# A change to a kernel

A Trainium2 kernel in raw Bass. Each change is traced through the code before it is run; then its result is given, and at the end why.

## The inputs

From the reference program:

~~~python
kernel_name = 'mk_dlrm_tower_d1_rec_r8_7f6306'
~~~

The reference program's inputs, by name, type and shape:

~~~text
r_dense_features: float32 [512, 128]
ids: int32 [512, 26]
tbl_0: float32 [125000, 128]
tbl_1: float32 [1000, 128]
tbl_2: float32 [12500, 128]
tbl_3: float32 [12500, 128]
tbl_4: float32 [12500, 128]
tbl_5: float32 [1250, 128]
tbl_6: float32 [1000, 128]
tbl_7: float32 [12500, 128]
tbl_8: float32 [12500, 128]
tbl_9: float32 [1250, 128]
tbl_10: float32 [12500, 128]
tbl_11: float32 [12500, 128]
tbl_12: float32 [1250, 128]
tbl_13: float32 [12500, 128]
tbl_14: float32 [1000, 128]
tbl_15: float32 [1250, 128]
tbl_16: float32 [1250, 128]
tbl_17: float32 [1250, 128]
tbl_18: float32 [1000, 128]
tbl_19: float32 [1000, 128]
tbl_20: float32 [1000, 128]
tbl_21: float32 [1000, 128]
tbl_22: float32 [1000, 128]
tbl_23: float32 [1250, 128]
tbl_24: float32 [1250, 128]
tbl_25: float32 [1250, 128]
W_top1: float32 [607, 512]
b_top1: float32 [512]
W_top2: float32 [512, 256]
b_top2: float32 [256]
W_top3: float32 [256, 1]
~~~

## The kernel

This version passes the check below.

~~~python
from contextlib import ExitStack
import concourse.bass as bass
from concourse import mybir
F32 = mybir.dt.float32
I32 = mybir.dt.int32
U32 = mybir.dt.uint32
F32R = mybir.dt.float32r
ALU = mybir.AluOpType
ACT = mybir.ActivationFunctionType
P = 128
B = 512
D = 128
F = 26
N = F + 1
TILES = B // P
H1, H2 = 512, 256
QUAD = 32
QUADS = P // QUAD
BLOCKS = P // QUADS
CHUNKS = 4
REPEAT = 5
ROWS = N + REPEAT
UNDER = [(0, 11, 5, ROWS), (1, 2, 1, ROWS), (2, 6, 1, ROWS), (3, 22, 1, ROWS)]
OVER = [(0, 1, 5, 7), (1, 12, 1, 15), (2, 17, 1, 21), (3, 7, 1, 10)]
TABLE_ROWS = [125000, 1000, 12500, 12500, 12500, 1250, 1000, 12500, 12500, 1250, 12500, 12500, 1250,
              12500, 1000, 1250, 1250, 1250, 1000, 1000, 1000, 1000, 1000, 1250, 1250, 1250]
LOOKED_UP = 10
TP = 125
SPREAD = 112
by_size = sorted(range(F), key=lambda f: TABLE_ROWS[f])
LOOKUPS = by_size[:LOOKED_UP]
GATHERED = by_size[LOOKED_UP:]
LAST = LOOKED_UP - 1
HALVED = LOOKED_UP - 2
DENSE_SLOT = REPEAT
GATHERED_SLOTS = list(range(DENSE_SLOT + 1, DENSE_SLOT + 1 + len(GATHERED)))
LOOKED_UP_SLOTS = [n for n in range(N) if n != DENSE_SLOT and n not in GATHERED_SLOTS]
SLOT_TABLE = [None] * N
for n, f in list(zip(GATHERED_SLOTS, GATHERED)) + list(zip(LOOKED_UP_SLOTS, LOOKUPS)):
    SLOT_TABLE[n] = f
NBLK = [TABLE_ROWS[f] // TP for f in LOOKUPS]
MAX_BLOCKS = max(NBLK)
SIZES = sorted(set(NBLK))
RAW = 3
PARTS = 2
HOT = 22
PER_COMPARE = 4
FIRST_COMPARE = 2
SUMS = 2
IDS = 3
FIRST_HOT = [sum(NBLK[:j]) for j in range(LOOKED_UP)]
BY_SCALAR = [2 if j < LAST else 3 for j in range(LOOKED_UP)]
BY_VECTOR = [n - m for n, m in zip(NBLK, BY_SCALAR)]
assert all(TABLE_ROWS[f] % TP == 0 for f in LOOKUPS)
PER_GROUP = 4
GROUPS = [GATHERED_SLOTS[a:a + PER_GROUP] for a in range(0, len(GATHERED), PER_GROUP)]
NG = len(GROUPS)
TURNS = [(t, g) for t in range(TILES) for g in range(NG)]
def runs(slots):
    out = []
    for i, n in enumerate(slots):
        if i and n == slots[i - 1] + 1:
            out[-1][2] = n + 1
        else:
            out.append([i, n, n + 1])
    return out
QUARTERS = H1 // P
WIDE = 2 * QUAD
BANKS = 4
RUN = BLOCKS // BANKS
PAIRS = P // 2
KEEP = 2
AHEAD = 3
WEIGHTS_AFTER = LAST
TURN_AFTER = [1, 2, 3, 4, 5, 6, 7]
LOOK_TURNS = []
for j in range(HALVED):
    LOOK_TURNS += [("look", j)] + [("turn", n) for n, after in enumerate(TURN_AFTER) if after == j]
    if j == 0:
        LOOK_TURNS += [("dense", 0)]
ONE_BANK = 12
VECTOR_TURNS = [1, 7, 8, 9, 10, 12, 14]
TENSOR_STEPS = LOOK_TURNS + [
    ("look half", 0), ("turn", 7), ("products", 0), ("look half", 1), ("turn", 8), ("turn", 9), ("products", 1),
    ("turn", 10), ("most of layer1", 0), ("turn", 11), ("rest of layer1", 0), ("products", 2), ("turn", 12),
    ("layer2", 0), ("turn", 13), ("layer1", 1), ("turn", 14), ("most of layer1", 2), ("turn", 15),
    ("rest of layer1", 2), ("products", 3), ("layer3", 0), ("layer2", 1), ("layer2", 2), ("last layer1", 3),
    ("layer3", 1), ("layer2", 3), ("layer3", 2), ("layer3", 3),
]
VECTOR_STEPS = [
    ("turn", 7), ("products", 0), ("turn", 8), ("turn", 9), ("weights", 0), ("products", 1), ("turn", 10),
    ("turn", 12), ("products", 2), ("turn", 14), ("products", 3), ("layer2", 3), ("layer3", 0), ("layer3", 1),
    ("layer3", 2), ("layer3", 3),
]
SCALAR_STEPS = [
    ("products", 0), ("look half", 1), ("products", 1), ("turn", 11), ("layer1", 0), ("products", 2), ("turn", 13),
    ("layer2", 0), ("layer1", 1), ("turn", 15), ("layer1", 2), ("products", 3), ("layer2", 1), ("layer2", 2),
    ("layer1", 3), ("layer2", 3),
]
def product_rows():
    held = {}
    for k, m, step, rows in UNDER + OVER:
        for c in range(CHUNKS):
            for n in range(rows):
                held[c, QUAD * k + n] = (n if n < N else n - N, m + c * step)
    where, seen = {}, set()
    for at, (n, m) in sorted(held.items()):
        if n != m and (min(n, m), max(n, m)) not in seen:
            seen.add((min(n, m), max(n, m)))
            where[at] = (n, m)
    assert len(seen) == N * (N - 1) // 2
    return where
def dlrm_tower(nc, dense, idx_rows, ids_look, tables, w1, w2, small, out):
    with ExitStack() as ctx:
        def sb(name, shape, dt=F32):
            return ctx.enter_context(nc.sbuf_tensor(name, shape, dt))
        def psum(name, shape):
            return ctx.enter_context(nc.psum_tensor(name, shape, F32))
        def sem(name):
            return ctx.enter_context(nc.semaphore(name))
        idx = sb("idx", [P, TILES, F], I32)
        dense_rows = sb("dense_rows", [P, TILES, D])
        vecs = sb("vecs", [P, KEEP, NG, PER_GROUP, D])
        vecs_t = sb("vecs_t", [P, TILES, PAIRS, ROWS, 2])
        dense_t = sb("dense_t", [P, TILES, P])
        ident = sb("ident", [P, P])
        w1_sb = sb("w1_sb", [P, 2 + CHUNKS, H1])
        w2_sb = sb("w2_sb", [P, H1 // P, H2])
        small_sb = sb("small_sb", [P, 8])
        b1_col, b2_col, w3_col = small_sb[:, 0:4], small_sb[:, 4:6], small_sb[:, 6:8]
        shared = sb("shared", [P, 2, 2, B])
        prods = shared[:, 0].rearrange("p t (c r) -> p t c r", r=P)
        h1 = shared[:, 1].rearrange("p t (c r) -> p t c r", r=P)
        third = sb("third", [P, 2, B])
        def distance(j, i):
            return shared[0:TP, j % 2, i, :] if i < 2 else third[0:TP, j % 2, :]
        h2 = sb("h2", [P, TILES, H2 // P, P])
        ids_rows = sb("ids_rows", [LOOKED_UP, B], I32)
        ids_rows_f = sb("ids_rows_f", [LOOKED_UP, B], F32R)
        pick = sb("pick", [LOOKED_UP, LOOKED_UP, P], F32R)
        row_of = sb("row_of", [P, len(SIZES), MAX_BLOCKS])
        table = sb("table", [P, RAW, MAX_BLOCKS, D])
        table_hi = sb("table_hi", [P, PARTS, MAX_BLOCKS, D], F32R)
        table_lo = sb("table_lo", [P, PARTS, MAX_BLOCKS, D], F32R)
        one_hot = sb("one_hot", [P, HOT, B], F32R)
        one = sb("one", [P, 1])
        warm = sb("warm", [P, 1])
        y_sb = table[0:1, 0, 0:TILES, :].rearrange("p t d -> p (t d)")
        bank = psum("bank", [P, 2 * BANKS, 512])
        turned = [bank[:, 2 + i, :].rearrange("p (s r) -> p s r", r=P) for i in range(2)]
        gram_cols = bank[:, BANKS:, 0:2 * N * RUN].rearrange("p k (m b) -> p k m b", b=RUN)
        looked_up = [bank[:, j % SUMS, :] for j in range(LOOKED_UP)]
        ids_ps = [bank[:, BANKS + i, :] for i in range(IDS)]
        first_ids_for_act = bank[:, BANKS + IDS, :]
        h1_banks = [bank[:, i, :].rearrange("p (o r) -> p o r", r=P) for i in (1, BANKS + 2, BANKS + 3, 0)]
        def h1_ps(t, o):
            return h1_banks[o][:, 0, :] if t == TILES - 1 else h1_banks[0 if t % 2 else 3][:, o, :]
        def h2_ps(t, o):
            if t == TILES - 1 and o == 1:
                return bank[:, BANKS, 0:P]
            return turned[1][:, o + 2 if t == 2 else o, :]
        y_ps = bank[0:1, 2, :].rearrange("o (t r) -> o t r", r=P)
        last_y_ps = bank[0:1, BANKS + 1, 0:P]
        idx_in = sem("idx_in")
        dense_in = sem("dense_in")
        w_in = sem("w_in")
        row_in = sem("row_in")
        pick_ok = sem("pick_ok")
        row_f_ok = sem("row_f_ok")
        ids_ps_ok = sem("ids_ps_ok")
        dense_ok = sem("dense_ok")
        dense_out = sem("dense_out")
        half_ok = sem("half_ok")
        table_in = [sem(f"table_in{i}") for i in range(RAW)]
        rows_ok = sem("rows_ok")
        hi_ok = sem("hi_ok")
        lo_ok = sem("lo_ok")
        one_ok = sem("one_ok")
        hot_dve = sem("hot_dve")
        hot_act = sem("hot_act")
        distance_ok = sem("distance_ok")
        hot_used = sem("hot_used")
        look_out = sem("look_out")
        gathered = [[sem(f"gathered{t}_{g}") for g in range(NG)] for t in range(TILES)]
        ident_zero = sem("ident_zero")
        ident_ok = sem("ident_ok")
        w_dense_ok = sem("w_dense_ok")
        turned_ok = sem("turned_ok")
        slots_act = sem("slots_act")
        slots_dve = sem("slots_dve")
        gram_ok = sem("gram_ok")
        half_gram_ok = sem("half_gram_ok")
        prods_dve = sem("prods_dve")
        prods_act = sem("prods_act")
        h1_ok = sem("h1_ok")
        h1_out = sem("h1_out")
        h2_ok = sem("h2_ok")
        h2_out = sem("h2_out")
        h2_dve = sem("h2_dve")
        y_ok = sem("y_ok")
        y_out = sem("y_out")
        stored = sem("stored")
        BY_ENGINE = (QUADS // 2) * (len(UNDER) + len(OVER))
        EARLY = (QUADS // 2) * len(UNDER)
        def looked(j):
            return FIRST_HOT[j] + NBLK[j]
        def pieces(n):
            return len(runs(GROUPS[n % NG]))
        def bank_of_turn(n):
            return n % 2 if n < ONE_BANK else 0
        def outs(by_vector, n):
            return sum(pieces(i) for i in range(n + 1) if (i in VECTOR_TURNS) == by_vector)
        def turn_is_out(engine, n):
            if n in VECTOR_TURNS:
                engine.wait_ge(slots_dve, outs(True, n))
            else:
                engine.wait_ge(slots_act, outs(False, n))
        def tile_is_out(engine, t):
            n = NG * (t + 1) - 1
            engine.wait_ge(slots_dve, outs(True, n))
            engine.wait_ge(slots_act, outs(False, n))
            engine.wait_ge(dense_out, 2)
        def load_table(engine, j):
            f = LOOKUPS[j]
            rows = tables[f].rearrange("(p c) d -> p c d", p=TP)
            if j >= RAW:
                engine.wait_ge(lo_ok, j - RAW + 1)
            for a, b in [(0, SPREAD), (SPREAD, TP)]:
                engine.dma_start(table[a:b, j % RAW, 0:NBLK[j], :], rows[a:b]).then_inc(table_in[j % RAW], 16)
        def copy_slots(engine, copy, done, n):
            t, g = TURNS[n]
            engine.wait_ge(turned_ok, n + 1)
            slots = GROUPS[g]
            src = turned[bank_of_turn(n)].rearrange("d s (r x) -> d s r x", x=2)
            for i, a, b in runs(slots):
                copy(vecs_t[:, t, :, a:b, :].rearrange("d r s x -> d s r x"), src[:, i:i + b - a]).then_inc(done, 1)
        def move_products(copy, t, q, part, banks):
            k, m, step, rows = part
            g, x = q // 2, q % 2
            m += x * N
            at = WIDE * x + QUAD * g
            src = gram_cols[QUAD * q:QUAD * q + rows, banks, m:m + (CHUNKS - 1) * step + 1:step, :]
            dst = prods[QUAD * k:QUAD * k + rows, t % 2, :, at + RUN * banks.start:at + RUN * banks.stop]
            return copy(dst.rearrange("p c (k b) -> p c k b", b=RUN), src.rearrange("p k c b -> p c k b"))
        def copy_products(engine, copy, done, t, quads):
            whole = slice(0, BANKS)
            first = BY_ENGINE * t
            if t >= 2:
                engine.wait_ge(h1_ok, QUARTERS * (t - 1))
            if t == TILES - 1:
                engine.wait_ge(half_gram_ok, 1)
                for q in quads:
                    for part in UNDER:
                        move_products(copy, t, q, part, slice(0, BANKS // 2)).then_inc(done, 1)
                first += EARLY
                whole = slice(BANKS // 2, BANKS)
            engine.wait_ge(gram_ok, t + 1)
            for q in quads:
                for part in UNDER:
                    move_products(copy, t, q, part, whole).then_inc(done, 1)
            for i, q in enumerate(quads):
                for n, part in enumerate(OVER):
                    engine.wait_ge(done, first + len(UNDER) * i + n + 1)
                    move_products(copy, t, q, part, slice(0, BANKS)).then_inc(done, 1)
        def copied(t):
            return BY_ENGINE * (t + 1) + (EARLY if t == TILES - 1 else 0)
        block = ctx.enter_context(nc.Block())
        @block.sync
        def _(sp):
            sp.dma_start(idx[:], idx_rows).then_inc(idx_in, 16)
            load_table(sp, 0)
            load_table(sp, 1)
            sp.dma_start(dense_rows[:], dense).then_inc(dense_in, 16)
            load_table(sp, 2)
            for j in range(3, LOOKED_UP):
                load_table(sp, j)
                if j == WEIGHTS_AFTER:
                    sp.dma_start(w1_sb[:], w1).then_inc(w_in, 16)
                    sp.dma_start(w2_sb[:], w2).then_inc(w_in, 16)
                    sp.dma_start(small_sb[:], small).then_inc(w_in, 16)
            sp.wait_ge(y_out, TILES)
            sp.dma_start(out.rearrange("b o -> o b"), y_sb).then_inc(stored, 16)
            sp.wait_ge(stored, 16)
        @block.gpsimd
        def _(pool):
            def gather(t, g):
                n = NG * t + g
                if n > AHEAD:
                    pool.wait_ge(turned_ok, n - AHEAD)
                for i, s in enumerate(GROUPS[g]):
                    f = SLOT_TABLE[s]
                    nc.gpsimd.indirect_dma_start(
                        out=vecs[:, t % KEEP, g, i, :], out_offset=None, in_=tables[f],
                        in_offset=bass.IndirectOffsetOnAxis(
                            ap=idx[:, t, f:f + 1].bitcast(U32), axis=0),
                    ).then_inc(gathered[t][g], 16)
            nc.gpsimd.memset(ident[:], 0.0).then_inc(ident_zero, 1)
            pool.wait_ge(ident_zero, 1)
            nc.gpsimd.affine_select(out=ident[:], in_=ident[:], compare_op=ALU.not_equal, fill=1.0, base=0,
                                    pattern=[[-1, P]], channel_multiplier=1).then_inc(ident_ok, 1)
            for i, nb in enumerate(SIZES):
                nc.gpsimd.iota(row_of[:, i, 0:nb], pattern=[[1, nb]], base=0, channel_multiplier=nb,
                               allow_small_or_imprecise_dtypes=True).then_inc(rows_ok, 1)
            pool.wait_ge(idx_in, 16)
            for t, g in TURNS:
                gather(t, g)
        @block.tensor
        def _(pe):
            def pairs_copied(t):
                pe.wait_ge(prods_dve, copied(t))
                pe.wait_ge(prods_act, copied(t))
            def quarter1_dense(t, o):
                nc.tensor.matmul(h1_ps(t, o), w1_sb[:, 0, o * P:(o + 1) * P], dense_t[:, t, :], start=True, stop=False)
            def quarter1_pairs(t, o):
                for c in range(CHUNKS):
                    mm = nc.tensor.matmul(h1_ps(t, o), w1_sb[:, 2 + c, o * P:(o + 1) * P], prods[:, t % 2, c, :],
                                          start=False, stop=(c == CHUNKS - 1))
                mm.then_inc(h1_ok, 1)
            def mlp1(t, quarters):
                for o in quarters:
                    if o == 0:
                        pairs_copied(t)
                        if t == 0:
                            pe.wait_ge(w_in, 48)
                            pe.wait_ge(w_dense_ok, 1)
                            pe.wait_ge(look_out, LOOKED_UP + SUMS)
                        else:
                            pe.wait_ge(h1_out, QUARTERS * (t - 1))
                    quarter1_dense(t, o)
                    quarter1_pairs(t, o)
            def mlp1_last():
                t = TILES - 1
                pe.wait_ge(h1_out, QUARTERS * (t - 1))
                quarter1_dense(t, 0)
                pairs_copied(t)
                quarter1_pairs(t, 0)
                for o in range(1, QUARTERS):
                    if o == QUARTERS - 1:
                        pe.wait_ge(h1_out, QUARTERS * t)
                    quarter1_dense(t, o)
                    quarter1_pairs(t, o)
            def mlp2(t):
                if t == 0:
                    turn_is_out(pe, ONE_BANK - 1)
                elif t != 2:
                    pe.wait_ge(h2_out, 2 * t)
                order = [(c, o) for c in range(QUARTERS) for o in range(2)] if t == TILES - 1 else \
                    [(c, o) for o in range(2) for c in range(QUARTERS)]
                for c, o in order:
                    if o == 0:
                        pe.wait_ge(h1_out, QUARTERS * t + c + 1)
                    mm = nc.tensor.matmul(h2_ps(t, o), w2_sb[:, c, o * P:(o + 1) * P], h1[:, t % 2, c, :],
                                          start=(c == 0), stop=(c == QUARTERS - 1))
                    if c == QUARTERS - 1:
                        mm.then_inc(h2_ok, 1)
            def mlp3(t):
                if t == 0:
                    turn_is_out(pe, len(TURNS) - 1)
                if t == TILES - 1:
                    pe.wait_ge(h2_dve, 1)
                    pe.wait_ge(h2_out, 2 * t + 1)
                else:
                    pe.wait_ge(h2_out, 2 * t + 2)
                to = last_y_ps if t == TILES - 1 else y_ps[:, t, :]
                for c in range(H2 // P):
                    mm = nc.tensor.matmul(to, w3_col[:, c:c + 1], h2[:, t, c, :], start=(c == 0),
                                          stop=(c == H2 // P - 1))
                mm.then_inc(y_ok, 1)
            def turn_dense():
                pe.wait_ge(ident_ok, 1)
                pe.wait_ge(dense_in, 16)
                for t in range(TILES):
                    mm = nc.tensor.transpose(turned[1][:, t, :], dense_rows[:, t, :], ident[:])
                mm.then_inc(dense_ok, 1)
            def turn(n):
                t, g = TURNS[n]
                pe.wait_ge(gathered[t][g], 16 * PER_GROUP)
                if n == 1:
                    pe.wait_ge(dense_out, 2)
                if n >= 2:
                    turn_is_out(pe, n - 1 if n > ONE_BANK else n - 2)
                for i in range(PER_GROUP):
                    mm = nc.tensor.transpose(turned[bank_of_turn(n)][:, i, :], vecs[:, t % KEEP, g, i, :], ident[:])
                mm.then_inc(turned_ok, 1)
            def spread_ids(j, to):
                nc.tensor.matmul(to, pick[:, j, :], ids_rows_f[:], start=True, stop=True).then_inc(ids_ps_ok, 1)
            def spread_first_ids():
                pe.wait_ge(pick_ok, 1)
                pe.wait_ge(row_f_ok, 1)
                spread_ids(0, ids_ps[0])
                spread_ids(0, first_ids_for_act)
                spread_ids(1, ids_ps[1])
            def spread_next_ids(j):
                if j == 0:
                    spread_ids(2, ids_ps[2])
                if j + IDS < LOOKED_UP:
                    pe.wait_ge(hot_dve, sum(BY_VECTOR[:j + 1]))
                    pe.wait_ge(distance_ok, sum(BY_SCALAR[:j + 1]))
                    spread_ids(j + IDS, ids_ps[j % IDS])
            def look_up(j):
                if j >= SUMS:
                    pe.wait_ge(look_out, j - SUMS + 1)
                pe.wait_ge(hi_ok, j + 1)
                for c in range(NBLK[j]):
                    k = FIRST_HOT[j] + c
                    if c < BY_VECTOR[j]:
                        pe.wait_ge(hot_dve, sum(BY_VECTOR[:j]) + c + 1)
                    else:
                        pe.wait_ge(hot_act, sum(BY_SCALAR[:j]) + c - BY_VECTOR[j] + 1)
                    nc.tensor.matmul(looked_up[j], table_hi[0:TP, j % PARTS, c, :], one_hot[0:TP, k % HOT, :],
                                     start=(c == 0), stop=False)
                spread_next_ids(j)
                pe.wait_ge(lo_ok, j + 1)
                for c in range(NBLK[j]):
                    k = FIRST_HOT[j] + c
                    nc.tensor.matmul(looked_up[j], table_lo[0:TP, j % PARTS, c, :], one_hot[0:TP, k % HOT, :],
                                     start=False, stop=(c == NBLK[j] - 1)).then_inc(hot_used, 1)
            def look_up_half(j, h):
                samples = slice(B // 2 * h, B // 2 * (h + 1))
                sums = looked_up[j][:, 0:B // 2]
                pe.wait_ge(look_out, j - SUMS + 1 + h * SUMS)
                if h == 0:
                    pe.wait_ge(hi_ok, j + 1)
                    if j == LAST:
                        pe.wait_ge(lo_ok, j + 1)
                parts = [(c, part) for c in range(NBLK[j]) for part in range(2)] if j == LAST else \
                    [(c, part) for part in range(2) for c in range(NBLK[j])]
                for n, (c, part) in enumerate(parts):
                    k = FIRST_HOT[j] + c
                    if h == 0 and part == 0 and c < BY_VECTOR[j]:
                        pe.wait_ge(hot_dve, sum(BY_VECTOR[:j]) + c + 1)
                    elif h == 0 and part == 0:
                        pe.wait_ge(hot_act, sum(BY_SCALAR[:j]) + c - BY_VECTOR[j] + 1)
                    elif h == 0 and c == 0:
                        pe.wait_ge(lo_ok, j + 1)
                    table_part = (table_hi, table_lo)[part]
                    mm = nc.tensor.matmul(sums, table_part[0:TP, j % PARTS, c, :], one_hot[0:TP, k % HOT, samples],
                                          start=(n == 0), stop=(n == len(parts) - 1))
                mm.then_inc(half_ok, 1)
            def products(t):
                tile_is_out(pe, t)
                pe.wait_ge(look_out, LOOKED_UP + SUMS * (t // 2))
                if t >= 1:
                    pe.wait_ge(prods_dve, BY_ENGINE * t)
                    pe.wait_ge(prods_act, BY_ENGINE * t)
                for b in range(BLOCKS):
                    for g in range(P // WIDE):
                        first = BLOCKS * g + b // 2 * 2
                        both = vecs_t[:, t, first:first + 2, :, b % 2]
                        mm = nc.tensor.matmul(gram_cols[WIDE * g:WIDE * (g + 1), b // RUN, :, b % RUN],
                                              both.rearrange("p x s -> p (x s)"), both[:, :, 0:N],
                                              start=True, stop=True)
                    if t == TILES - 1 and b == BLOCKS // 2 - 1:
                        mm.then_inc(half_gram_ok, 1)
                mm.then_inc(gram_ok, 1)
            spread_first_ids()
            for step, i in TENSOR_STEPS:
                if step == "turn":
                    turn(i)
                elif step == "dense":
                    turn_dense()
                elif step == "look":
                    look_up(i)
                elif step == "look half":
                    for j in range(HALVED, LOOKED_UP):
                        look_up_half(j, i)
                elif step == "products":
                    products(i)
                elif step == "layer1":
                    mlp1(i, range(QUARTERS))
                elif step == "most of layer1":
                    mlp1(i, range(QUARTERS - 1))
                elif step == "rest of layer1":
                    mlp1(i, range(QUARTERS - 1, QUARTERS))
                elif step == "last layer1":
                    mlp1_last()
                elif step == "layer2":
                    mlp2(i)
                else:
                    mlp3(i)
        @block.vector
        def _(dve):
            def copy_y(t):
                dve.wait_ge(y_ok, TILES if t == TILES - 1 else TILES - 1)
                y = y_sb[:, t * P:(t + 1) * P].rearrange("o (b x y) -> o x b y", x=2, y=2)
                y_from = last_y_ps if t == TILES - 1 else y_ps[:, t, :]
                nc.vector.tensor_copy(y, y_from.rearrange("o (x b y) -> o x b y", x=2, y=2)).then_inc(y_out, 1)
            def last_relu2():
                t, o = TILES - 1, 1
                dve.wait_ge(h2_ok, 2 * t + o + 1)
                nc.vector.tensor_scalar(h2[:, t, o, :], h2_ps(t, o), b2_col[:, o:o + 1], 0.0, ALU.add, ALU.max)\
                    .then_inc(h2_dve, 1)
            def make_one_hot(j):
                dve.wait_ge(ids_ps_ok, j + 2 if j else 1)
                if j:
                    dve.wait_ge(distance_ok, sum(BY_SCALAR[:j + 1]))
                c = 0
                while c < BY_VECTOR[j]:
                    k = FIRST_HOT[j] + c
                    n = min(PER_COMPARE if j else FIRST_COMPARE, BY_VECTOR[j] - c, HOT - k % HOT)
                    if k + n > HOT:
                        dve.wait_ge(hot_used, k + n - HOT)
                    ids = ids_ps[j % IDS][0:TP, :].unsqueeze(1)
                    rows = row_of[0:TP, SIZES.index(NBLK[j]), c:c + n].unsqueeze(2)
                    nc.vector.tensor_tensor(one_hot[0:TP, k % HOT:k % HOT + n, :], ids.to_broadcast([TP, n, B]),
                                            rows.to_broadcast([TP, n, B]), ALU.is_equal).then_inc(hot_dve, n)
                    c += n
                    if j == LAST and c == PER_COMPARE:
                        split_table(j)
            def split_table(j):
                dve.wait_ge(hi_ok, j + 1)
                if j >= PARTS:
                    dve.wait_ge(hot_used, looked(j - PARTS))
                nc.vector.tensor_tensor(table_lo[0:TP, j % PARTS, 0:NBLK[j], :], table[0:TP, j % RAW, 0:NBLK[j], :],
                                        table_hi[0:TP, j % PARTS, 0:NBLK[j], :].bitcast(F32),
                                        ALU.subtract).then_inc(lo_ok, 1)
            nc.vector.memset(one[:], 1.0).then_inc(one_ok, 1)
            dve.wait_ge(ident_ok, 1)
            nc.vector.tensor_copy(pick[:], ident[0:LOOKED_UP, 0:LOOKED_UP].unsqueeze(2).to_broadcast(
                [LOOKED_UP, LOOKED_UP, P])).then_inc(pick_ok, 1)
            dve.wait_ge(rows_ok, len(SIZES))
            for j in range(LOOKED_UP):
                make_one_hot(j)
                for n, after in enumerate(TURN_AFTER):
                    if after == j - 2 and n in VECTOR_TURNS:
                        copy_slots(dve, nc.vector.tensor_copy, slots_dve, n)
                if j < LAST:
                    split_table(j)
            for step, i in VECTOR_STEPS:
                if step == "turn":
                    copy_slots(dve, nc.vector.tensor_copy, slots_dve, i)
                elif step == "products":
                    copy_products(dve, nc.vector.tensor_copy, prods_dve, i, [0, 1])
                elif step == "weights":
                    dve.wait_ge(w_in, 48)
                    nc.vector.tensor_tensor(w1_sb[:, 0, :], w1_sb[:, 0, :], w1_sb[:, 1, :], ALU.add)\
                        .then_inc(w_dense_ok, 1)
                elif step == "layer2":
                    last_relu2()
                else:
                    copy_y(i)
        @block.scalar
        def _(act):
            def relu1(t):
                if t == 0:
                    act.wait_ge(w_in, 48)
                if t >= 2:
                    act.wait_ge(h2_ok, 2 * (t - 1))
                if t < TILES - 1:
                    act.wait_ge(h1_ok, QUARTERS * (t + 1))
                for o in range(QUARTERS):
                    if t == TILES - 1:
                        act.wait_ge(h1_ok, QUARTERS * t + o + 1)
                    nc.scalar.activation(h1[:, t % 2, o, :], h1_ps(t, o), ACT.Relu,
                                         bias=b1_col[:, o:o + 1]).then_inc(h1_out, 1)
            def relu2(t):
                halves = 1 if t == TILES - 1 else 2
                act.wait_ge(h2_ok, 6 if t == 1 else 2 * t + halves)
                for o in range(halves):
                    nc.scalar.activation(h2[:, t, o, :], h2_ps(t, o), ACT.Relu,
                                         bias=b2_col[:, o:o + 1]).then_inc(h2_out, 1)
            def table_hi_part(j):
                act.wait_ge(table_in[j % RAW], 32 * (j // RAW + 1))
                if j >= PARTS:
                    act.wait_ge(hot_used, looked(j - PARTS))
                nc.scalar.copy(table_hi[0:TP, j % PARTS, 0:NBLK[j], :], table[0:TP, j % RAW, 0:NBLK[j], :])\
                    .then_inc(hi_ok, 1)
            def move_sums(j, tiles, sums):
                s = LOOKED_UP_SLOTS[j]
                again = s + N if s < REPEAT else s
                slots = vecs_t[:, tiles, :, s:again + 1:N, :].rearrange("p t r s x -> p s (t r) x")
                sums = sums.rearrange("p (s r x) -> p s r x", s=1, x=2)
                nc.scalar.copy(slots, sums.to_broadcast(slots.shape)).then_inc(look_out, 1)
            def slots_of_lookup(j):
                act.wait_ge(hot_used, looked(j))
                move_sums(j, slice(0, TILES), looked_up[j])
            def slots_of_half(j, h):
                act.wait_ge(half_ok, SUMS * h + j - HALVED + 1)
                move_sums(j, slice(TILES // 2 * h, TILES // 2 * (h + 1)), looked_up[j][:, 0:B // 2])
            def copy_dense():
                act.wait_ge(dense_ok, 1)
                slot = vecs_t[:, :, :, DENSE_SLOT:DENSE_SLOT + 1, :].rearrange("p t r s x -> p s (t r) x")
                nc.scalar.copy(slot, turned[1].rearrange("p t (r s x) -> p s (t r) x", s=1, x=2)).then_inc(dense_out, 1)
                nc.scalar.copy(dense_t[:].rearrange("d t (x b y) -> d t x b y", x=2, y=2),
                               turned[1].rearrange("d t (b x y) -> d t x b y", x=2, y=2)).then_inc(dense_out, 1)
            def make_distances(j):
                if j == 0:
                    act.wait_ge(rows_ok, len(SIZES))
                act.wait_ge(ids_ps_ok, j + 2)
                ids = ids_ps[j % IDS] if j else first_ids_for_act
                for i in range(BY_SCALAR[j]):
                    c = BY_VECTOR[j] + i
                    if j >= 2 and i < BY_SCALAR[j - 2]:
                        act.wait_ge(hot_act, sum(BY_SCALAR[:j - 2]) + i + 1)
                    at = row_of[0:TP, SIZES.index(NBLK[j]), c:c + 1]
                    nc.scalar.activation(distance(j, i), ids[0:TP, :], ACT.Square, bias=at,
                                         scale=-1.0).then_inc(distance_ok, 1)
            def make_one_hot_blocks(j):
                for i in range(BY_SCALAR[j]):
                    k = FIRST_HOT[j] + BY_VECTOR[j] + i
                    act.wait_ge(distance_ok, sum(BY_SCALAR[:j]) + i + 1)
                    if k >= HOT:
                        act.wait_ge(hot_used, k - HOT + 1)
                    nc.scalar.activation(one_hot[0:TP, k % HOT, :], distance(j, i), ACT.Relu,
                                         bias=one[0:TP], scale=-1.0).then_inc(hot_act, 1)
            act.dma_start(ids_rows[:], ids_look).then_inc(row_in, 16)
            act.wait_ge(one_ok, 1)
            nc.scalar.activation(warm[:], one[:], ACT.Relu)
            act.wait_ge(row_in, 16)
            nc.scalar.copy(ids_rows_f[:], ids_rows[:]).then_inc(row_f_ok, 1)
            table_hi_part(0)
            make_distances(0)
            make_one_hot_blocks(0)
            make_distances(1)
            table_hi_part(1)
            make_distances(2)
            make_one_hot_blocks(1)
            for j in range(LOOKED_UP):
                if j < HALVED:
                    slots_of_lookup(j)
                else:
                    slots_of_half(j, 0)
                if j + PARTS < LOOKED_UP:
                    table_hi_part(j + PARTS)
                    if j + IDS < LOOKED_UP:
                        make_distances(j + IDS)
                    make_one_hot_blocks(j + PARTS)
                if j == 0:
                    copy_dense()
                for n, after in enumerate(TURN_AFTER):
                    if after == j and n not in VECTOR_TURNS:
                        copy_slots(act, nc.scalar.copy, slots_act, n)
            for step, t in SCALAR_STEPS:
                if step == "turn":
                    copy_slots(act, nc.scalar.copy, slots_act, t)
                elif step == "look half":
                    for j in range(HALVED, LOOKED_UP):
                        slots_of_half(j, t)
                elif step == "products":
                    copy_products(act, nc.scalar.copy, prods_act, t, [2, 3])
                elif step == "layer1":
                    relu1(t)
                else:
                    relu2(t)
def kernel(**inputs):
    import numpy as np
    import concourse.bacc as bacc
    from concourse.bass_utils import run_bass_kernel_spmd
    nc = bacc.Bacc("TRN2", target_bir_lowering=False, num_devices=1)
    arrays = {}
    def given(name, a):
        a = np.ascontiguousarray(a)
        arrays[name] = a
        return nc.dram_tensor(name, a.shape, mybir.dt.from_np(a.dtype), kind="ExternalInput").ap()
    w = np.asarray(inputs["W_top1"])
    w1 = np.zeros((P, 2 + CHUNKS, H1), w.dtype)
    w1[:, 0] = w[0:D]
    w1[:, 1] = w[w.shape[0] - D:]
    number = {}
    for n in range(N):
        for m in range(n + 1, N):
            number[n, m] = len(number)
    feature = [0 if n == DENSE_SLOT else 1 + SLOT_TABLE[n] for n in range(N)]
    for (c, p), pair in product_rows().items():
        w1[p, 2 + c] = w[D + number[tuple(sorted(feature[s] for s in pair))]]
    w2 = np.asarray(inputs["W_top2"]).reshape(H1 // P, P, H2).transpose(1, 0, 2)
    cols = [np.asarray(inputs[k]).reshape(-1, P).T for k in ("b_top1", "b_top2", "W_top3")]
    ids = np.asarray(inputs["ids"])
    dense = given("dense", np.asarray(inputs["r_dense_features"]).reshape(TILES, P, D).transpose(1, 0, 2))
    idx_rows = given("idx_rows", ids.reshape(TILES, P, F).transpose(1, 0, 2))
    ids_look = given("ids_look", ids.T[LOOKUPS].reshape(LOOKED_UP, B))
    tables = [given(f"tbl_{f}", inputs[f"tbl_{f}"]) for f in range(F)]
    w1 = given("w1", w1)
    w2 = given("w2", w2)
    small = given("small", np.concatenate(cols, axis=1))
    out = nc.dram_tensor("y", (B, 1), F32, kind="ExternalOutput").ap()
    dlrm_tower(nc, dense, idx_rows, ids_look, tables, w1, w2, small, out)
    r = run_bass_kernel_spmd(nc, [arrays], core_ids=[0])
    return r.results[0]["y"]
~~~

## The check

Each version is built for the chip and then run in the instruction-level simulator with its race detector on. The run must end, and the outputs must be finite and agree with the reference within bounds. A version can fail by a data race, a semaphore race, a deadlock, NaN or inf, wrong values, a read of memory that it has not written, or a refusal by the build. The simulator fills memory that was never written with NaN and refuses most reads of bytes that still belong to an earlier tile.

## Change 1, to the kernel above

~~~diff
--- before.py
+++ after.py
@@ -71,7 +71,9 @@
 PAIRS = P // 2
 KEEP = 2
 AHEAD = 3
-WEIGHTS_AFTER = LAST
+WEIGHTS_FROM = 6
+W1_PIECES = 2 + CHUNKS
+W2_PIECES = QUARTERS // 2
 TURN_AFTER = [1, 2, 3, 4, 5, 6, 7]
 LOOK_TURNS = []
 for j in range(HALVED):
@@ -274,10 +276,15 @@
             load_table(sp, 2)
             for j in range(3, LOOKED_UP):
                 load_table(sp, j)
-                if j == WEIGHTS_AFTER:
-                    sp.dma_start(w1_sb[:], w1).then_inc(w_in, 16)
-                    sp.dma_start(w2_sb[:], w2).then_inc(w_in, 16)
-                    sp.dma_start(small_sb[:], small).then_inc(w_in, 16)
+            sp.dma_start(small_sb[:], small).then_inc(w_in, 16)
+            for i in range(W1_PIECES + W2_PIECES):
+                t, g = TURNS[WEIGHTS_FROM + i // 2]
+                sp.wait_ge(gathered[t][g], 16 * (2 * (i % 2) + 2))
+                if i < W1_PIECES:
+                    sp.dma_start(w1_sb[:, i, :], w1[:, i, :]).then_inc(w_in, 16)
+                else:
+                    c = 2 * (i - W1_PIECES)
+                    sp.dma_start(w2_sb[:, c:c + 2, :], w2[:, c:c + 2, :]).then_inc(w_in, 16)
             sp.wait_ge(y_out, TILES)
             sp.dma_start(out.rearrange("b o -> o b"), y_sb).then_inc(stored, 16)
             sp.wait_ge(stored, 16)
@@ -321,7 +328,7 @@
                     if o == 0:
                         pairs_copied(t)
                         if t == 0:
-                            pe.wait_ge(w_in, 48)
+                            pe.wait_ge(w_in, 16 * (1 + W1_PIECES + W2_PIECES))
                             pe.wait_ge(w_dense_ok, 1)
                             pe.wait_ge(look_out, LOOKED_UP + SUMS)
                         else:
@@ -532,7 +539,7 @@
                 elif step == "products":
                     copy_products(dve, nc.vector.tensor_copy, prods_dve, i, [0, 1])
                 elif step == "weights":
-                    dve.wait_ge(w_in, 48)
+                    dve.wait_ge(w_in, 16 * (1 + W1_PIECES + W2_PIECES))
                     nc.vector.tensor_tensor(w1_sb[:, 0, :], w1_sb[:, 0, :], w1_sb[:, 1, :], ALU.add)\
                         .then_inc(w_dense_ok, 1)
                 elif step == "layer2":
@@ -543,7 +550,7 @@
         def _(act):
             def relu1(t):
                 if t == 0:
-                    act.wait_ge(w_in, 48)
+                    act.wait_ge(w_in, 16 * (1 + W1_PIECES + W2_PIECES))
                 if t >= 2:
                     act.wait_ge(h2_ok, 2 * (t - 1))
                 if t < TILES - 1:
~~~

### Trace

1. The diff, in order.
- Constants: `WEIGHTS_AFTER` goes. `WEIGHTS_FROM = 6`, `W1_PIECES = 2 + CHUNKS` = 6 and `W2_PIECES = QUARTERS // 2` = 2 arrive.
- Sync block: three whole loads inside the table loop become one `small_sb` load and eight slice loads of `w1_sb` and `w2_sb`. Each slice load follows a wait on `gathered[t][g]`; all increment `w_in`.
- `mlp1`, the vector "weights" step and `relu1`: the `w_in` wait goes from 48 to 16 * (1 + 6 + 2) = 144.

2. Names and definition order. `QUARTERS` = 512 // 128 = 4 is defined above the new constants, and so is `CHUNKS` = 4. `WEIGHTS_AFTER` was read only in the removed `if`. `TURNS` is a module list of 16 pairs, since GATHERED has 26 - 10 = 16 features and `NG` = 4. Nothing is undefined.

3. Do the slices cover the buffers? `w1_sb` is `[P, 2 + CHUNKS, H1]`, so its middle dim is 6, and i = 0..5 writes each plane once. DRAM `w1` has the same shape [128, 6, 512]. For i = 6, c = 0 and planes 0:2 of `w2_sb` are written. For i = 7, c = 2 and planes 2:4 are written. The middle dim of `w2_sb` is H1 // P = 4, so coverage is complete and nothing overlaps. Each slice keeps the partition in dim 0 and contiguous 512-element or 2 x 256-element rows, with fp32 on both sides. These are legal plain loads on the sync queue.

4. Can a reader of weights start early? The increments of `w_in` are 16 for small and 8 x 16 for pieces, 144 in total. The readers wait for exactly the total: `dve.wait_ge(w_in, 16 * (1 + W1_PIECES + W2_PIECES))`, the same on PE at t = 0 and on ACT at t = 0. `b1_col`, `b2_col` and `w3_col` live in `small_sb`. Its load is among the nine, and PE and ACT pass their t = 0 waits before later uses. The in-place add on plane 0 follows the 144 wait, and PE reads plane 0 after `w_dense_ok` >= 1. All nine increments are needed to meet 144, so this wait is unambiguous.

5. Is there a circular wait through the sync queue? The pieces run i = 0..7 with turn numbers 6, 6, 7, 7, 8, 8, 9, 9. As (t, g) these are (1,2), (1,2), (1,3), (1,3), (2,0), (2,0), (2,1), (2,1). The thresholds `16 * (2 * (i % 2) + 2)` alternate 32, 64. The last needs gather 9 complete. That gather waits `turned_ok` >= 9 - 3 = 6, which PE reaches at turn 5 in the lookup phase. Vector does "turn" 7, "products" 0, "turn" 8, "turn" 9, and only then "weights". None of these vector steps needs `w_in`. PE's first `w_in` wait is in "most of layer1", after turns 8, 9 and 10. The lookup tables are all issued before the first new wait: `load_table(sp, 9)` waits `lo_ok` >= 7, from `split_table(6)`, which uses no weights. The chain ends without a cycle.

6. Does the output store still come last? `sp.wait_ge(y_out, TILES)` is unchanged and lies after the eight loads on the same sequencer. `y_sb` aliases `table` slot 0, untouched by the new loads.

7. Now the threshold itself. The producer in `gather` is a loop of four: `nc.gpsimd.indirect_dma_start(...).then_inc(gathered[t][g], 16)` for i = 0..3, with no wait between the four. The semaphore ends at 64. PE waits `pe.wait_ge(gathered[t][g], 16 * PER_GROUP)` = 64, which only the sum of all four meets. The sync engine now waits for 32 first.

8. Which increments can bring `gathered[1][2]` to 32? If the gathers landed strictly in issue order, the first two would. Is that order given? The Trainium skill's page on DMA says a SWDGE transfer posts +1 from each of the 16 engines as its part lands. It also says that two DMAs in flight on one semaphore let the later one's early increments fill the count for the earlier. Nothing orders transfers across the engines, so issue order on the pool queue does not close this. The 32 can be made of gathers 0 and 1, of 0 and 2, or of partial counts from all four.

9. Does any other line make the 32 exact? The `turned_ok` wait in `gather` runs once per group, before the first of its four DMAs, and spaces groups rather than members. `pool.wait_ge(idx_in, 16)` is earlier still. So four unordered increments stand against a wait at half their sum, at i = 0, 2, 4 and 6, on groups (1,2), (1,3), (2,0) and (2,1).

10. Is data harmed by passing the 32 early? The sync engine does not read `vecs`. It then writes `w1_sb` or `w2_sb` planes, which have no earlier accesser. No data race and no wrong value follows; the wait only paces the loads. The ambiguity is in the semaphore: a wait that different increments can meet. The check includes semaphore races as their own failure.

11. The remaining waits at i = 1, 3, 5, 7 are at 64, the full sum, and are exact. Elsewhere the kernel keeps this discipline: `table_in[j % RAW]` is waited at 32 per pair, with the next pair on that slot held by `lo_ok`, and `dense_in`, `idx_in` and `row_in` have one load each. The partial threshold is new with this change.

12. Weighing. Sizes, coverage, totals and progress close. No values change. What stays open is the wait at 32 on `gathered[1][2]`, the first of four such waits, met by any mix of four in-flight gathers. Whether the detector treats DMAs of one pool queue as ordered is the remaining doubt; by the hardware's completion rules they are not. The forecast is a semaphore race at that wait, with a pass as the alternative.

Verdict before the run: it fails with a semaphore race (chance of passing: 24 in 100).

### Result

The version failed with a semaphore race.

~~~text
SemaphoreRace: SP (I-83) waits for semaphore $128 gathered1_2 >= 32, which can be met by Pool (I-188) (incremented it to 16), Pool (I-191) (incremented it to 32) and also by Pool (I-194) (incremented it to 48), Pool (I-197) (incremented it to 64): on hardware the wait may pass after either.
~~~

## Trying a fix

Step 8 found this: SP (I-83) waits for 32 on `gathered1_2`, and Pool I-188, I-191, I-194 and I-197 each add 16. Only 64 counts all four. The same line also gives 32 for groups (1,3), (2,0) and (2,1), so it must wait for the full sum at every piece.

~~~diff
--- before.py
+++ after.py
@@ -280,5 +280,5 @@
             for i in range(W1_PIECES + W2_PIECES):
                 t, g = TURNS[WEIGHTS_FROM + i // 2]
-                sp.wait_ge(gathered[t][g], 16 * (2 * (i % 2) + 2))
+                sp.wait_ge(gathered[t][g], 16 * PER_GROUP)
                 if i < W1_PIECES:
                     sp.dma_start(w1_sb[:, i, :], w1[:, i, :]).then_inc(w_in, 16)
~~~

Each paced load now waits for 64, the whole sum of its group, so no other increment can stand in. Two pieces still follow each of groups 6 to 9. The last wait needs group 9 as before, which depends on no weights, so no cycle appears. The nine loads still total 144 on `w_in`. The remaining risk is a second fault that the first one hid; the traced coverage and waits make that small. Chance of passing: 93 in 100.

The patched version passed the check.

The run confirms that full-sum waits end the semaphore race and that no second fault was hidden; the patched version was not run on a chip. The patch cures the fault. It gives up the half-group spacing between the two pieces of a group: at odd i the wait repeats a threshold of 64 that the sync engine has already passed, so it holds nothing back. The pacing by group stays, and no other partial threshold on `gathered` is printed.

## Why change 1 failed

The deciding rule is in the DMA page of the Trainium skill: transfers in flight that share one semaphore may fill its count in any mix, and only the full sum shows that all have landed. Before the change the only wait on `gathered` was PE's, at `16 * PER_GROUP`, and the sync engine issued the weight loads without waiting on the gathers.

On a chip the wait could pass on any mix of the four gathers. The code shows no harm from that: the sync engine reads no `vecs`, the weight planes have no earlier access, and every reader waits for `w_in` at 144. Chip behaviour was not run.

The trace in hindsight. The forecast was right. Steps 7 and 8 decided it, and step 9 found nothing that makes the 32 exact. The message also settles the doubt in step 12 for this wait: the detector does not treat the increments of these four gathers of one Pool queue on `gathered1_2` as ordered. Step 10 holds, since early passage touches only `w1_sb` and `w2_sb`. The patched version agrees with step 5 that the sync waits form no cycle, and with step 11 that a wait at 64 is exact.

To carry over. When a new wait reuses a semaphore that several DMAs increment in flight, compare its threshold with the full sum of those increments. A threshold below that sum is safe only if each increment it does not count is ordered after the wait or after the increments that it counts. With neither order it is a semaphore race, even if the wait only paces other loads and guards no data.
